# A change to a kernel

A Trainium2 kernel in Tile for eight cores. Each change is traced through the code before it is run; then its result is given, and at the end why.

## The inputs

From the reference program:

~~~python
kernel_name = 'mk_xattn_ffn_d1_seqx_r2_380688'
~~~

The reference program's inputs, by name, type and shape, before any split over the cores:

~~~text
x: bfloat16 [8, 512, 1024]
ctx_512: bfloat16 [8, 512, 256]
L0_ffn_select_weight: bfloat16 [8, 1024, 8]
L0_ffn_select_mean_diff: bfloat16 [8, 1024]
L0_ffn_imp_center: bfloat16 [8]
L0_ffn_imp_slope: bfloat16 [8]
L0_ffn_lora_update: bfloat16 [8, 1024, 8]
L0_ffn_lora_degen: bfloat16 [8, 1024, 8]
L0_ffn_bias_w: bfloat16 [8, 1024]
L0_ffn_debias_w: bfloat16 [8, 1024]
~~~

## The kernel

This version passes the check below.

~~~python
from contextlib import ExitStack
import concourse.bass as bass
from concourse import mybir
from concourse.kernels.custom_comms.operand import get_peer_info
from concourse.libnrt import ArmIdentity
BF = mybir.dt.bfloat16
F32 = mybir.dt.float32
ALU = mybir.AluOpType
ACTF = mybir.ActivationFunctionType
AX = mybir.AxisListType
ET = mybir.EngineType
E = 1024
EPS = 1e-5
SCALE = 1.0 / (32.0 ** 0.5)
KMAX2 = (75.0 / (32.0 * SCALE)) ** 2
NCH = 4
def input_shard_spec():
    s = (("core_a", "core_b", "hbm"), None, None)
    return {"x": s, "ctx_512": s}
def chip(arm):
    base = int(arm) - int(arm) % 8
    by_rank = {a.logical % 8: a.pa for a in (ArmIdentity(base + j, n=512) for j in range(8))}
    return [by_rank[r] for r in range(8)]
def kernel(tc, ins, outs):
    nc = tc.nc
    x, ctx = ins["x"], ins["ctx_512"]
    out = outs[0]
    st = ExitStack()
    const = st.enter_context(tc.sbuf_pool(name="const", bufs=1))
    work = st.enter_context(tc.sbuf_pool(name="work", bufs=3))
    fx = st.enter_context(tc.sbuf_pool(name="fx", bufs=2))
    ptp = st.enter_context(tc.sbuf_pool(name="ptp", bufs=5))
    ps_s = st.enter_context(tc.psum_pool(name="ps_s", bufs=2))
    ps_o = st.enter_context(tc.psum_pool(name="ps_o", bufs=1))
    ps_m = st.enter_context(tc.psum_pool(name="ps_m", bufs=1))
    x_all = const.tile([128, 4, E], BF, name="x_all")
    x_sb = [x_all[:, i, :] for i in range(4)]
    c_sb = const.tile([128, 4, 256], BF, name="c_sb")
    nc.sync.dma_start(out=x_sb[0][:, 0:512], in_=x[0, 0:128, 0:512])
    nc.scalar.dma_start(out=c_sb[:], in_=ctx[0].rearrange("(p c) e -> p c e", p=128))
    nc.sync.dma_start(out=x_sb[0][:, 512:1024], in_=x[0, 0:128, 512:1024])
    for qc in range(1, 4):
        nc.sync.dma_start(out=x_sb[qc], in_=x[0, qc * 128:(qc + 1) * 128, :])
    w_raw = const.tile([128, 8, 4, 16], BF, name="w_raw")
    u_raw = const.tile([128, 8, 4, 16], BF, name="u_raw")
    g_raw = const.tile([128, 8, 4, 16], BF, name="g_raw")
    mdb = const.tile([24, E], BF, name="mdb")
    dgT = const.tile([73, E], BF, name="dgT")
    mdn = const.tile([24, E], BF, name="mdn")
    nc.sync.dma_start(out=mdn[0:8, :], in_=ins["L0_ffn_select_mean_diff"][:, :])
    nc.sync.dma_start(out=mdn[8:16, :], in_=ins["L0_ffn_debias_w"][:, :])
    nc.sync.dma_start(out=mdn[16:24, :], in_=ins["L0_ffn_bias_w"][:, :])
    for t_, nm in ((w_raw, "L0_ffn_select_weight"), (u_raw, "L0_ffn_lora_update"), (g_raw, "L0_ffn_lora_degen")):
        for v in range(4):
            for g in range(2):
                nc.sync.dma_start(
                    out=t_[32 * v:32 * v + 32].rearrange("p n (h g) r -> p (n h) g r", h=2)[:, :, g],
                    in_=ins[nm].ap().rearrange("n (h v g p b) s -> v g p (n h) (b s)", h=2, v=4, g=2, p=32, b=2)[v, g])
    cen_b = const.tile([128, 8], BF, name="cen_b")
    slp_b = const.tile([128, 8], BF, name="slp_b")
    nc.scalar.dma_start(out=cen_b[:], in_=ins["L0_ffn_imp_center"].ap().rearrange("(o n) -> o n", o=1).broadcast_to([128, 8]))
    nc.scalar.dma_start(out=slp_b[:], in_=ins["L0_ffn_imp_slope"].ap().rearrange("(o n) -> o n", o=1).broadcast_to([128, 8]))
    ident = const.tile([128, 128], BF, name="ident")
    nc.gpsimd.memset(ident[:], 1.0)
    nc.gpsimd.affine_select(out=ident[:], in_=ident[:], compare_op=ALU.is_equal, fill=0.0, base=0,
                            pattern=[[-1, 128]], channel_multiplier=1)
    zed = const.tile([128, 512], BF, name="zed")
    nc.vector.memset(zed[:], 0.0)
    kT = const.tile([128, 2, 4, 128], BF, name="kT")
    v_sb = const.tile([128, 4, 8, 33], BF, name="v_sb")
    nc.gpsimd.memset(v_sb[:], 1.0)
    HEAT = 768
    other = [0]
    def transpose(out, in_):
        other[0] += in_.shape[-1] if len(in_.shape) == 2 else 128
        nc.tensor.transpose(out, in_, ident[0:in_.shape[0], 0:in_.shape[0]])
    def matmul(out, n, **kw):
        other[0] += n
        nc.tensor.matmul(out, **kw)
    qT = [const.tile([128, 8, 128], BF, name=f"qT{i}") for i in range(4)]
    mhalf = const.tile([128, 1], F32, name="mhalf")
    nc.gpsimd.memset(mhalf[:], -0.5)
    def rstd(ve):
        rs = work.tile([128, 1], F32, tag="rs", name="rs")
        nc.gpsimd.tensor_tensor(out=rs[:], in0=ve[:], in1=mhalf[:], op=ALU.pow)
        return rs
    def prep_q(c):
        stt = work.tile([128, 2, 6], F32, tag="bst", name="bst")
        for hf in range(2):
            nc.vector.bn_stats(out=stt[:, hf, :], in_=x_sb[c][:, hf * 512:(hf + 1) * 512])
            if c and not hf:
                yield
        mv = work.tile([128, 2], F32, tag="mv", name="mv")
        nc.vector.bn_aggr(out=mv[:], in_=stt[:])
        ve = work.tile([128, 1], F32, tag="ve", name="ve")
        nc.vector.tensor_scalar_add(ve[:], mv[:, 1:2], EPS)
        rs = rstd(ve)
        yield
        q = [None, None]
        def norm(half):
            q[half] = work.tile([128, 4, 4, 32], BF, tag=f"q{half}", name="q")
            nc.vector.tensor_scalar(
                out=q[half][:].rearrange("p g v d -> p v g d"),
                in0=x_sb[c][:, half * 512:(half + 1) * 512].rearrange("p (v g d) -> p v g d", v=4, g=4),
                scalar1=mv[:, 0:1], scalar2=rs[:, 0:1], op0=ALU.subtract, op1=ALU.mult)
        def trans(half):
            pq = ps_m.tile([128, 4, 128], BF, tag="m", name="pq")
            for g in range(4):
                transpose(pq[:, g, :], q[half][:, g].rearrange("p v d -> p (v d)"))
            nc.vector.tensor_copy(qT[c][:, half * 4:half * 4 + 4, :], pq[:])
        norm(0)
        if c == 0:
            yield
        norm(1)
        yield
        if c == 1:
            pq = ps_m.tile([128, 8, 128], BF, tag="m", name="pq")
            for g in range(8):
                transpose(pq[:, g, :], q[g // 4][:, g % 4].rearrange("p v d -> p (v d)"))
            nc.vector.tensor_copy(qT[c][:], pq[:])
            yield
            return
        trans(0)
        yield
        trans(1)
        yield
    pk = [ps_s.tile([128, 4, 128], BF, tag="s", name=f"pk{i}") for i in range(2)]
    def warm(k):
        spot = ps_o.tile([128, 512], F32, tag="o", name="spot")
        for _ in range(k):
            nc.tensor.matmul(spot[:, 0:256], lhsT=zed[:, 0:128], rhs=zed[:, 0:256], start=True, stop=True)
    def prep_k(half):
        for t in range(4):
            nc.tensor.transpose(pk[half][:, t, :], c_sb[:, t, half * 128:(half + 1) * 128], ident[:])
    def copy_k(half, copy):
        copy(kT[:, half], pk[half][:])
    blk4 = const.tile([128, 4], BF, name="blk4")
    ones1 = const.tile([128, 1], BF, name="ones1")
    nc.vector.memset(ones1[:], 1.0)
    ksq = [const.tile([128, 4, 128], BF, name=f"ksq{i}") for i in range(2)]
    unsafe = const.tile([1, 1], mybir.dt.int32, name="unsafe")
    def k_norms():
        nrm = ps_s.tile([128, 2, 4, 4], F32, tag="s", name="nrm")
        for half in range(2):
            for t in range(4):
                nc.tensor.matmul(nrm[:, half, t, :], lhsT=ksq[half][:, t, :], rhs=blk4[:], start=True, stop=True)
        big = work.tile([128, 32], BF, tag="big", name="big")
        nc.vector.tensor_scalar(out=big[:], in0=nrm[:].rearrange("p a b c -> p (a b c)"), scalar1=KMAX2, scalar2=None,
                                op0=ALU.is_gt)
        yield
        cnt = ps_s.tile([1, 32], F32, tag="s", name="cnt")
        nc.tensor.matmul(cnt[:], lhsT=ones1[:], rhs=big[:], start=True, stop=True)
        nc.vector.tensor_reduce(out=unsafe[:], in_=cnt[:], axis=AX.X, op=ALU.max)
        yield
    def exact_attention():
        with tc.For_i(0, 4) as c:
            def xs(c0, w):
                return x_all[:, bass.ds(c, 1), bass.ds(c0, w)].rearrange("p o f -> p (o f)")
            stt = fx.tile([128, 2, 6], F32, tag="bst", name="bst")
            for hf in range(2):
                nc.vector.bn_stats(out=stt[:, hf, :], in_=xs(hf * 512, 512))
            mv = fx.tile([128, 2], F32, tag="mv", name="mv")
            nc.vector.bn_aggr(out=mv[:], in_=stt[:])
            ve = fx.tile([128, 1], F32, tag="ve", name="ve")
            nc.vector.tensor_scalar_add(ve[:], mv[:, 1:2], EPS)
            rs = fx.tile([128, 1], F32, tag="rs", name="rs")
            nc.gpsimd.tensor_tensor(out=rs[:], in0=ve[:], in1=mhalf[:], op=ALU.pow)
            qx = fx.tile([128, 2, 4, 128], BF, tag="qx", name="qx")
            for half in range(2):
                q = fx.tile([128, 4, 4, 32], BF, tag="q", name="q")
                nc.vector.tensor_scalar(
                    out=q[:].rearrange("p g v d -> p v g d"),
                    in0=xs(half * 512, 512).rearrange("p (v g d) -> p v g d", v=4, g=4),
                    scalar1=mv[:, 0:1], scalar2=rs[:, 0:1], op0=ALU.subtract, op1=ALU.mult)
                pq = ps_m.tile([128, 4, 128], BF, tag="m", name="pq")
                for g in range(4):
                    nc.tensor.transpose(pq[:, g, :], q[:, g].rearrange("p v d -> p (v d)"), ident[:])
                nc.vector.tensor_copy(qx[:, half], pq[:])
            with tc.For_i(0, 2) as half:
                ks = fx.tile([128, 512], BF, tag="ks", name="ks")
                nc.vector.tensor_copy(ks[:], kT[:, bass.ds(half, 1)].rearrange("p o c k -> p (o c k)"))
                vs = fx.tile([128, 4, 4, 33], BF, tag="vs", name="vs")
                nc.vector.tensor_copy(vs[:], v_sb[:, :, bass.ds(half * 4, 4), :])
                with tc.For_i(0, 4) as g:
                    qs = fx.tile([128, 128], BF, tag="qs", name="qs")
                    nc.vector.tensor_copy(qs[:], qx[:, bass.ds(half, 1), bass.ds(g, 1)].rearrange("p a b k -> p (a b k)"))
                    for kvl in range(4):
                        b = kvl * 32
                        sx = ps_s.tile([128, 512], F32, tag="s", name="sx")
                        nc.tensor.matmul(sx[:], lhsT=qs[b:b + 32, :], rhs=ks[b:b + 32, :],
                                         start=True, stop=True, tile_position=(b, 0))
                        nm = fx.tile([128, 1], F32, tag="nm", name="nm")
                        nc.vector.tensor_reduce(out=nm[:], in_=sx[:], axis=AX.X, op=ALU.max)
                        nc.vector.tensor_scalar(out=nm[:], in0=nm[:], scalar1=-SCALE, scalar2=None, op0=ALU.mult)
                        px = fx.tile([128, 4, 128], BF, tag="px", name="px")
                        nc.scalar.activation(out=px[:].rearrange("p c k -> p (c k)"), in_=sx[:], func=ACTF.Exp,
                                             scale=SCALE, bias=nm[:, 0:1])
                        pp = ps_m.tile([128, 4, 128], BF, tag="m", name="pp")
                        for t in range(4):
                            nc.tensor.transpose(pp[:, t, :], px[:, t, :], ident[:])
                        pxT = fx.tile([128, 4, 128], BF, tag="pxT", name="pxT")
                        nc.vector.tensor_copy(pxT[:], pp[:])
                        ox = ps_o.tile([128, 33], F32, tag="o", name="ox")
                        for t in range(4):
                            nc.tensor.matmul(ox[:], lhsT=pxT[:, t, :],
                                             rhs=vs[:, t, kvl, :],
                                             start=(t == 0), stop=(t == 3))
                        rx = fx.tile([128, 1], F32, tag="rx", name="rx")
                        nc.vector.reciprocal(rx[:], ox[:, 32:33])
                        xc = xs(half * 512 + g * 32 + kvl * 128, 32)
                        nc.vector.scalar_tensor_tensor(out=xc, in0=ox[:, 0:32], scalar=rx[:, 0:1], in1=xc,
                                                       op0=ALU.mult, op1=ALU.add)
        nc.vector.memset(kT[:], 0.0)
        nc.vector.memset(v_sb[:, :, :, 0:32], 0.0)
    wall = const.tile([128, 8, 8, 17], BF, name="wall")
    cmb = const.tile([128, 8, 17], F32, name="cmb")
    mean1 = const.tile([128, 128], BF, name="mean1")
    nc.gpsimd.memset(mean1[:], 1.0 / E)
    cen_s = const.tile([128, 8], F32, name="cen_s")
    FEAT = dict(h=2, v=4, g=2, p=32, b=2)
    def prep_ffn():
        nc.gpsimd.memset(dgT[64:73, :], 1.0)
        nc.gpsimd.tensor_tensor(out=cen_s[:], in0=cen_b[:], in1=slp_b[:], op=ALU.mult)
        nc.gpsimd.tensor_copy(wall[:, :, :, 0:8].rearrange("p k n s -> p n k s"),
                              w_raw[:].rearrange("p n j (b s) -> p n (j b) s", b=2))
        for hf in range(2):
            nc.vector.tensor_copy(mdb[:, hf * 512:hf * 512 + 512].rearrange("n (g v e) -> n v g e", g=2, v=4),
                                  mdn[:, hf * 512:hf * 512 + 512].rearrange("n (v g e) -> n v g e", g=2, v=4))
        yield
        pm = ps_m.tile([128, 8, 24], BF, tag="m", name="pm")
        mv_ = mdb[:].rearrange("n (j p b) -> n j b p", j=4, b=2)
        for kb in range(8):
            transpose(pm[:, kb, :], mv_[:, kb // 2, kb % 2])
        mdT = const.tile([128, 8, 24], BF, name="mdT")
        nc.vector.tensor_copy(mdT[:], pm[:])
        yield
        nc.gpsimd.tensor_scalar(out=wall[:, :, :, 8], in0=mdT[:, :, 0:8], scalar1=-2.0, scalar2=None, op0=ALU.mult)
        nc.gpsimd.tensor_copy(wall[:, :, :, 9:17].rearrange("p k n s -> p n k s"),
                              u_raw[:].rearrange("p n j (b s) -> p n (j b) s", b=2))
        msk = const.tile([16, 8, 17], F32, name="msk")
        nc.gpsimd.memset(msk[:], -1.0)
        nc.gpsimd.memset(msk[:, :, 8:9], -0.5)
        nc.gpsimd.affine_select(out=msk[:, :, 0:9], in_=msk[:, :, 0:9], compare_op=ALU.is_equal, fill=0.0, base=0,
                                pattern=[[-1, 8], [0, 9]], channel_multiplier=1)
        nc.gpsimd.affine_select(out=msk[:, :, 9:17], in_=msk[:, :, 9:17], compare_op=ALU.is_equal, fill=0.0, base=-8,
                                pattern=[[-1, 8], [0, 8]], channel_multiplier=1)
        ones16 = const.tile([16, 128], F32, name="ones16")
        nc.gpsimd.memset(ones16[:], 1.0)
        yield
        gal = const.tile([128, 8, 8, 9], BF, name="gal")
        nc.gpsimd.tensor_copy(gal[:, :, :, 0:8].rearrange("p k n h -> p n k h"),
                              g_raw[:].rearrange("p n j (b h) -> p n (j b) h", b=2))
        nc.gpsimd.tensor_copy(gal[:, :, :, 8], mdT[:, :, 16:24])
        yield
        wk = [const.tile([128, 4 >> i, 136], F32 if i < 2 else BF, name=f"wk{i}") for i in range(3)]
        wv8 = wall[:].rearrange("p k n s -> p k (n s)")
        for i in range(3):
            a, m = (wv8, 4) if i == 0 else (wk[i - 1], 4 >> i)
            nc.gpsimd.tensor_tensor(out=wk[i][:], in0=a[:, 0:m], in1=a[:, m:2 * m], op=ALU.add)
        pc = ps_m.tile([16, 8, 17], F32, tag="m", name="pc")
        for kb in range(8):
            matmul(pc[:].rearrange("p n s -> p (n s)"), 136, lhsT=mdT[:, kb, 0:16],
                             rhs=wall[:, kb].rearrange("p n s -> p (n s)"), start=(kb == 0), stop=(kb == 7))
            if kb == 3:
                yield
        cm = const.tile([16, 8, 17], F32, name="cm")
        nc.vector.tensor_tensor(out=cm[:], in0=pc[:], in1=msk[:], op=ALU.mult)
        yield
        dv_ = dgT[0:72, :].rearrange("r (h v g p b) -> r h g b v p", **FEAT)
        def degen(hf):
            pd = ps_m.tile([72, 4, 128], BF, tag="m", name="pd")
            for kk in range(4):
                transpose(pd[:, kk, :], gal[:, hf * 4 + kk].rearrange("p n h -> p (n h)"))
            for g in range(2):
                nc.vector.tensor_copy(dv_[:, hf, g], pd[:, g * 2:g * 2 + 2].rearrange("r b (v p) -> r b v p", v=4))
        degen(0)
        yield
        degen(1)
        yield
        pcs = ps_m.tile([128, 136], F32, tag="m", name="pcs")
        nc.tensor.matmul(pcs[:], lhsT=mean1[:], rhs=wk[2][:, 0], start=True, stop=True)
        wm = const.tile([128, 136], BF, name="wm")
        nc.vector.tensor_copy(wm[:], pcs[:])
        for hf in range(2):
            wv = wall[:, hf * 4:hf * 4 + 4].rearrange("p k n s -> p k (n s)")
            nc.gpsimd.tensor_tensor(out=wv, in0=wv, in1=wm[:].unsqueeze(1).broadcast_to([128, 4, 136]),
                                    op=ALU.subtract)
        yield
        pb = ps_m.tile([128, 136], F32, tag="m", name="pb")
        nc.tensor.matmul(pb[:], lhsT=ones16[:], rhs=cm[:].rearrange("p n s -> p (n s)"), start=True, stop=True)
        nc.vector.tensor_copy(cmb[:].rearrange("p n s -> p (n s)"), pb[:])
        yield
    prio = const.tile([128, 8], F32, name="prio")
    nc.gpsimd.iota(prio[:], pattern=[[-1, 8]], base=8, channel_multiplier=0, allow_small_or_imprecise_dtypes=True)
    prn = [const.tile([128, 8, 18], F32, name=f"prn{ci}") for ci in range(NCH)]
    for ci in range(NCH):
        nc.vector.memset(prn[ci][:, :, 17:18], 1.0)
    x2 = [const.tile([128, E], BF, name=f"x2_{ci}") for ci in range(NCH)]
    xT = [const.tile([128, 8, 128], BF, name=f"xT{ci}") for ci in range(NCH)]
    PIECES = [[(0, E)], [(0, E)], [(0, 512), (512, 512)], [(c0, 256) for c0 in range(0, E, 256)]]
    SEM0 = [0, 1, 2, 4]
    gat = [[const.tile([128, 8, w], BF, name=f"gat{ci}_{c0}") for c0, w in PIECES[ci]] for ci in range(NCH)]
    bst2 = [const.tile([128, 4, 6], F32, name=f"bst2_{ci}") for ci in range(NCH)]
    class Round:
        def __init__(self, ci, half, gp, left):
            self.ci, self.half, self.gp, self.left, self.po = ci, half, gp, left, None
            self.closing = half == 1 and gp == 1
    def heads():
        for ci in range(NCH):
            for half in range(2):
                for gp in range(2):
                    r = Round(ci, half, gp, 8)
                    for gi in range(2):
                        for kvl in range(4):
                            yield ci, r, half, gp * 2 + gi, kvl
    def qk_exp(hs):
        sc = ps_s.tile([128, 3, 4, 128], F32, tag="s", name="sc")
        fill, other[0] = HEAT - other[0], 0
        if fill < 128:
            other[0] = min(-fill, 384)
        for f0 in range(0, fill if fill >= 128 else 0, 512):
            w = min(fill - f0, 512)
            nc.tensor.matmul(sc[:, f0 // 512].rearrange("p t k -> p (t k)")[:, 0:w], lhsT=zed[:, 0:128],
                             rhs=zed[:, 0:w], start=True, stop=True)
        for t in range(4):
            for i, (ci, r, half, g, kvl) in enumerate(hs):
                b = kvl * 32
                nc.tensor.matmul(sc[:, i, t], lhsT=kT[b:b + 32, half, t, :],
                                 rhs=qT[ci][b:b + 32, half * 4 + g], start=True, stop=True, tile_position=(b, 0))
        pt = ptp.tile([128, 3, 4, 128], BF, tag="pt", name="pt")
        n = len(hs)
        nc.scalar.activation(out=pt[:, 0:n].rearrange("p a b c -> p (a b c)"),
                             in_=sc[:, 0:n].rearrange("p a b c -> p (a b c)"), func=ACTF.Exp, scale=SCALE)
        while pre:
            pre.pop(0)()
        return pt
    def fv(r):
        j = r.half * 2 + r.gp
        return x2[r.ci][:, j * 256:j * 256 + 256]
    def natural(ap, c0, w):
        v0, h0 = c0 % 512 // 128, c0 // 512
        return ap.rearrange("p (h g v e) -> p h v g e", h=2, g=2, v=4)[:, h0, v0:v0 + w // 128]
    def pv(hd, pt):
        ci, r, half, g, kvl = hd
        if r.po is None:
            r.po = ps_o.tile([128, 8, 33], F32, tag="o", name="po")
        for t in range(4):
            nc.tensor.matmul(r.po[:, kvl * 2 + g % 2, :], lhsT=pt[:, t, :],
                             rhs=v_sb[:, t, half * 4 + kvl, :], start=(t == 0), stop=(t == 3))
        r.left -= 1
        if r.left:
            return
        rc = work.tile([128, 8], F32, tag="rc", name="rc")
        nc.vector.reciprocal(rc[:], r.po[:, :, 32])
        on = work.tile([128, 8, 32], F32, tag="on", name="on")
        nc.vector.tensor_tensor(out=on[:], in0=r.po[:, :, 0:32],
                                in1=rc[:].unsqueeze(2).broadcast_to([128, 8, 32]), op=ALU.mult)
        eng = nc.vector if r.closing else nc.gpsimd
        eng.tensor_tensor(out=fv(r).rearrange("p (k e) -> p k e", k=4),
                          in0=x_sb[ci][:, half * 512:half * 512 + 512].rearrange("p (k g e) -> p k g e", k=4, g=2)[:, :, r.gp],
                          in1=on[:].rearrange("p (k g) d -> p k (g d)", g=2), op=ALU.add)
    def stats(r):
        nc.vector.bn_stats(out=bst2[r.ci][:, r.half * 2 + r.gp, :], in_=fv(r))
    def turn(*rr):
        n = 2 * len(rr)
        ptr = pst([128, n, 128], BF, "ptr")
        for i in range(n):
            xv = fv(rr[i // 2]).rearrange("t (p b) -> t b p", b=2)
            transpose(ptr[:, i, :], xv[:, i % 2])
        j = (rr[0].half * 2 + rr[0].gp) * 2
        if tail[0]:
            yield
        nc.vector.tensor_copy(xT[rr[0].ci][:, j:j + n], ptr[:])
        yield
    tail = [False]
    spare = [False]
    pre = []
    turns = [0]
    def pst(shape, dt, name):
        turns[0] += spare[0]
        if turns[0] % 3:
            return ps_s.tile(shape, dt, tag="s", name=name)
        return ps_m.tile(shape, dt, tag="m", name=name)
    def ffn(ci, cc):
        mv = work.tile([128, 2], F32, tag="mv2", name="mv2")
        nc.vector.bn_aggr(out=mv[:], in_=bst2[ci][:])
        ve = work.tile([128, 1], F32, tag="ve2", name="ve2")
        nc.vector.tensor_scalar_add(ve[:], mv[:, 1:2], EPS)
        rs = rstd(ve)
        if tail[0]:
            yield
        sm = work.tile([128, 3], F32, tag="sm", name="sm")
        nc.gpsimd.tensor_scalar(out=sm[:, 0:1], in0=rs[:], scalar1=-1.0, scalar2=None, op0=ALU.mult)
        nc.gpsimd.tensor_scalar(out=sm[:, 1:2], in0=rs[:], scalar1=1.0, scalar2=None, op0=ALU.add)
        nc.gpsimd.tensor_tensor(out=sm[:, 2:3], in0=rs[:], in1=mv[:, 0:1], op=ALU.mult)
        hh = work.tile([128, 1], F32, tag="hh", name="hh")
        nc.vector.reciprocal(hh[:], ve[:])
        nc.vector.tensor_scalar(out=hh[:], in0=hh[:], scalar1=-E * EPS, scalar2=float(E), op0=ALU.mult, op1=ALU.add)
        yield
        pr = pst([128, 8, 17], F32, "pr")
        for kb in range(8):
            matmul(pr[:].rearrange("p n s -> p (n s)"), 136, lhsT=xT[ci][:, kb],
                             rhs=wall[:, kb].rearrange("p n s -> p (n s)"), start=(kb == 0), stop=(kb == 7))
            if kb == 3 and not tail[0]:
                yield
        df = work.tile([128, 8, 8], F32, tag="df", name="df")
        den = work.tile([128, 8], F32, tag="den", name="den")
        num = work.tile([128, 8], F32, tag="num", name="num")
        nc.vector.scalar_tensor_tensor(out=prn[ci][:, :, 0:17], in0=pr[:], scalar=rs[:, 0:1], in1=cmb[:],
                                       op0=ALU.mult, op1=ALU.add)
        nc.vector.tensor_scalar_add(den[:], prn[ci][:, :, 8], hh[:, 0:1])
        nc.vector.tensor_tensor(out=df[:], in0=prn[ci][:, :, 0:8], in1=prn[ci][:, :, 0:8], op=ALU.mult)
        nc.vector.reciprocal(den[:], den[:])
        nc.vector.tensor_reduce(out=num[:], in_=df[:], axis=AX.X, op=ALU.add)
        nc.vector.tensor_tensor(out=den[:], in0=den[:], in1=slp_b[:], op=ALU.mult)
        nc.vector.tensor_tensor(out=num[:], in0=num[:], in1=den[:], op=ALU.mult)
        nc.vector.tensor_tensor(out=num[:], in0=num[:], in1=cen_s[:], op=ALU.subtract)
        ez = work.tile([128, 8], F32, tag="ez", name="ez")
        def expz():
            nc.scalar.activation(out=ez[:], in_=num[:], func=ACTF.Exp, scale=-1.0)
        if tail[0]:
            expz()
        else:
            pre.append(expz)
        yield
        dd = work.tile([128, 8], F32, tag="dd", name="dd")
        nc.vector.tensor_scalar_add(dd[:], ez[:], 1.0)
        dm = work.tile([128, 1], F32, tag="dm", name="dm")
        nc.vector.tensor_reduce(out=dm[:], in_=dd[:], axis=AX.X, op=ALU.min)
        oh = work.tile([128, 8], F32, tag="oh", name="oh")
        nc.vector.scalar_tensor_tensor(out=oh[:], in0=dd[:], scalar=dm[:, 0:1], in1=prio[:],
                                       op0=ALU.is_equal, op1=ALU.mult)
        gm = work.tile([128, 1], F32, tag="gm", name="gm")
        nc.vector.reciprocal(gm[:], dm[:])
        cm = work.tile([128, 1], F32, tag="cm", name="cm")
        nc.vector.tensor_reduce(out=cm[:], in_=oh[:], axis=AX.X, op=ALU.max)
        z = work.tile([128, 73], BF, tag="z", name="z")
        nc.vector.tensor_scalar(out=z[:, 72:73], in0=gm[:], scalar1=-1.0, scalar2=sm[:, 2:3], op0=ALU.add, op1=ALU.mult)
        nc.vector.tensor_scalar(out=oh[:], in0=oh[:], scalar1=cm[:, 0:1], scalar2=gm[:, 0:1],
                                op0=ALU.is_equal, op1=ALU.mult)
        nc.vector.tensor_tensor(out=z[:, 0:72].rearrange("p (n s) -> p n s", s=9), in0=prn[ci][:, :, 9:18],
                                in1=oh[:].unsqueeze(2).broadcast_to([128, 8, 9]), op=ALU.mult)
        x_scale = work.tile([128, 1], F32, tag="xsc", name="x_scale")
        nc.vector.tensor_scalar(out=x_scale[:], in0=gm[:], scalar1=sm[:, 0:1], scalar2=sm[:, 1:2], op0=ALU.mult, op1=ALU.add)
        if ci == NCH - 1:
            xs = work.tile([128, 256], F32, tag="xs", name="xs")
            nc.vector.tensor_scalar(out=xs[:].rearrange("p (v g e) -> p v g e", g=2, e=64), in0=natural(x2[ci][:], 0, 256),
                                    scalar1=x_scale[:, 0:1], scalar2=None, op0=ALU.mult)
        yield
        pz = pst([73, 128], BF, "pz")
        transpose(pz[:], z[:])
        zT = work.tile([73, 128], BF, tag="zT", name="zT")
        nc.vector.tensor_copy(zT[:], pz[:])
        yield
        for pi, (c0, w) in enumerate(PIECES[ci]):
            y = gat[ci][pi]
            for c1 in range(0, w, 512):
                w1 = min(w, 512)
                cs = c0 + c1
                pf = pst([128, w1], F32, "pf")
                matmul(pf[:], w1 // 2, lhsT=zT[:], rhs=dgT[:, cs:cs + w1], start=True, stop=True)
                if ci == NCH - 1 and pi == 0:
                    nc.vector.tensor_tensor(out=y[:, 0, :], in0=pf[:], in1=xs[:], op=ALU.add)
                    continue
                yv = y[:, 0, c1:c1 + w1].rearrange("p (v g e) -> p v g e", g=2, e=64)
                pv_ = pf[:].rearrange("p (v g e) -> p v g e", g=2, e=64)
                for g in range(2):
                    nc.vector.scalar_tensor_tensor(out=yv[:, :, g], in0=natural(x2[ci][:], cs, w1)[:, :, g],
                                                   scalar=x_scale[:, 0:1], in1=pv_[:, :, g], op0=ALU.mult, op1=ALU.add)
                if c1 + 512 < w:
                    yield
            sem = cc.sems[SEM0[ci] + pi]
            for arm in tc.SwitchCoreId([ET.Pool], n=256):
                rank = arm.logical % 8
                pas = chip(arm)
                if rank == 0:
                    cc.wait_entry_barrier(synchronizes=[y[:, 1:8, :]])
                    cc.wait_inc(sem, sum(get_peer_info(pas[r], pas[0]).peer_dma_mask.bit_count()
                                         for r in range(1, 8)), acquire=[y[:, 1:8, :]])
                else:
                    p = get_peer_info(arm.pa, pas[0])
                    cc.remote_dma(y[:, rank, :], y[:, 0, :], remote_sem=sem, pid=p.peer_pid,
                                  routing_id=p.peer_routing_id, dma_engine_mask=p.peer_dma_mask)
            if ci < NCH - 1:
                for arm in tc.SwitchCoreId([ET.SP], n=256):
                    if arm.logical % 8 == 0:
                        nc.sync.dma_start(out=out[:, ci * 128:ci * 128 + 128, c0:c0 + w].rearrange("r t f -> t r f"),
                                          in_=y[:])
            yield
        if ci == NCH - 1:
            for arm in tc.SwitchCoreId([ET.SP], n=256):
                if arm.logical % 8 == 0:
                    for pi, (c0, w) in enumerate(PIECES[ci]):
                        nc.sync.dma_start(out=out[0, ci * 128:ci * 128 + 128, c0:c0 + w], in_=gat[ci][pi][:, 0, :])
                    for pi, (c0, w) in enumerate(PIECES[ci]):
                        nc.sync.dma_start(
                            out=out[1:8, ci * 128:ci * 128 + 128, c0:c0 + w].rearrange("r t f -> t r f"),
                            in_=gat[ci][pi][:, 1:8, :])
    with tc.collective(replica_groups=[list(range(8))], shared_outs=[g[:, 1:8, :] for gs in gat for g in gs],
                       sems=8) as cc:
        A, B, C = 0, 1, 2
        sched = {}
        def plan(gen, k0, *when):
            for dk, slot in when:
                sched.setdefault((k0 + dk, slot), []).append(gen)
        def run(k, slot):
            for gen in sched.pop((k, slot), []):
                next(gen, None)
        man = tc.manual_schedule(engines={ET.PE, ET.Activation, ET.DVE, ET.Pool})
        man.__enter__()
        pq0 = prep_q(0)
        next(pq0)
        nc.vector.tensor_reduce(out=blk4[:], in_=ident[:].rearrange("p (k d) -> p k d", d=32), axis=AX.X, op=ALU.max)
        warm(13)
        prep_k(0)
        prep_k(1)
        warm(4)
        for hf in range(2):
            nc.scalar.activation(out=ksq[hf][:], in_=pk[hf][:], func=ACTF.Square)
        copy_k(1, nc.scalar.copy)
        copy_k(0, nc.vector.tensor_copy)
        nc.gpsimd.tensor_copy(v_sb[:, :, :, 0:32], c_sb[:].rearrange("p c (k d) -> p c k d", d=32))
        kn = k_norms()
        next(pq0)
        next(kn)
        warm(4)
        next(pq0)
        next(kn)
        next(pq0)
        warm(3)
        flag = nc.values_load(unsafe[0:1, 0:1], min_val=0, max_val=128)
        with tc.If(flag > 0, preferred_fallthrough_block=False):
            exact_attention()
        plan(pq0, 1, (0, C))
        plan(prep_q(1), 0, (1, B), (1, C), (2, C), (3, C))
        plan(prep_ffn(), 0, (1, B), (2, C), (3, B), (3, C), (4, B), (4, C), (5, C), (6, C), (7, B), (8, B))
        plan(prep_q(2), 8, (-4, C), (-3, B), (2, C), (4, B), (8, B))
        plan(prep_q(3), 16, (-1, B), (1, C), (2, C), (4, B), (8, B))
        hs = list(heads())
        todo = []
        pts = []
        def after(h):
            nonlocal first, last_turn
            k, slot = (h + 1) // 4 + 1 - (h % 4 == 3), B if h % 4 == 1 else C
            r = hs[h][1] if h >= 0 else None
            if slot == C:
                if r is not None and r.left == 0:
                    j = r.half * 2 + r.gp
                    if h == len(hs) - 1:
                        last_turn = turn(r)
                        next(last_turn)
                    elif j == 0:
                        first = r
                    elif j == 1:
                        plan(turn(first, r), k + 1, (2, C) if r.ci == 0 else (0, C))
                    elif j == 2:
                        first = r
                        if r.ci == NCH - 1:
                            plan(turn(r), k + 1, (0, C))
                    else:
                        plan(turn(first, r), k + 1, (0, B))
                    if r.closing:
                        stats(r)
                    else:
                        todo.append((k + 1, r))
                if k and k % 8 == 0 and k < 32:
                    plan(ffn(k // 8 - 1, cc), k, (1, B), (2, B), (3, B), (4, C), (6, B),
                         (6, C), (7, B) if k == 24 else (7, C), (8, C), (8, C))
            run(k, slot)
            if slot == C:
                while todo and todo[0][0] <= k:
                    stats(todo.pop(0)[1])
        first = last_turn = None
        done = 0
        tiles = [hs[i:i + 3] for i in range(0, len(hs), 3)]
        for i in range(len(tiles) + 1):
            if i < len(tiles):
                pts.append(qk_exp(tiles[i]))
                spare[0] = i == len(tiles) - 1
            if i == 0:
                run(0, B)
                run(0, C)
                warm(5)
                continue
            if i == 1:
                warm(2)
            n = 0
            while done < (3 * i - 3 if i < len(tiles) else len(hs)) and n < (4 if i < len(tiles) else 16):
                tail[0] = done >= len(hs) - 4
                pv(hs[done], pts[done // 3][:, done % 3])
                if done % 2:
                    after(done)
                done += 1
                n += 1
                if done % 8 == 0 and i < len(tiles):
                    break
        for key in sorted(sched):
            run(*key)
        end = ffn(NCH - 1, cc)
        next(end)
        next(last_turn)
        for _ in end:
            pass
        man.__exit__(None, None, None)
    st.close()
~~~

## The check

Each version is built for the chip and then run in the instruction-level simulator with its race detector on. The run must end, and the outputs must be finite and agree with the reference within bounds. A version can fail by a data race, a semaphore race, a deadlock, NaN or inf, wrong values, a read of memory that it has not written, or a refusal by the build. The simulator fills memory that was never written with NaN and refuses most reads of bytes that still belong to an earlier tile. Tile gives a tile its slot at its first write; tiles of one tag take their slots in the order in which the code first writes them, while other ready work may be reordered; a deadlock over slots is found when the kernel is built.

## Change 1, to the kernel above

~~~diff
--- before.py
+++ after.py
@@ -72,8 +72,8 @@
     HEAT = 768
     other = [0]
     def transpose(out, in_):
-        other[0] += in_.shape[-1] if len(in_.shape) == 2 else 128
-        nc.tensor.transpose(out, in_, ident[0:in_.shape[0], 0:in_.shape[0]])
+        other[0] += in_.shape[0]
+        nc.tensor.transpose(out, in_, ident[:])
     def matmul(out, n, **kw):
         other[0] += n
         nc.tensor.matmul(out, **kw)
@@ -230,7 +230,7 @@
         pm = ps_m.tile([128, 8, 24], BF, tag="m", name="pm")
         mv_ = mdb[:].rearrange("n (j p b) -> n j b p", j=4, b=2)
         for kb in range(8):
-            transpose(pm[:, kb, :], mv_[:, kb // 2, kb % 2])
+            nc.tensor.transpose(pm[:, kb, :], mv_[:, kb // 2, kb % 2], ident[0:24, 0:24])
         mdT = const.tile([128, 8, 24], BF, name="mdT")
         nc.vector.tensor_copy(mdT[:], pm[:])
         yield
@@ -316,8 +316,6 @@
     def qk_exp(hs):
         sc = ps_s.tile([128, 3, 4, 128], F32, tag="s", name="sc")
         fill, other[0] = HEAT - other[0], 0
-        if fill < 128:
-            other[0] = min(-fill, 384)
         for f0 in range(0, fill if fill >= 128 else 0, 512):
             w = min(fill - f0, 512)
             nc.tensor.matmul(sc[:, f0 // 512].rearrange("p t k -> p (t k)")[:, 0:w], lhsT=zed[:, 0:128],
@@ -532,7 +530,7 @@
         with tc.If(flag > 0, preferred_fallthrough_block=False):
             exact_attention()
         plan(pq0, 1, (0, C))
-        plan(prep_q(1), 0, (1, B), (1, C), (2, C), (3, C))
+        plan(prep_q(1), 0, (1, B), (1, C), (2, C), (4, C))
         plan(prep_ffn(), 0, (1, B), (2, C), (3, B), (3, C), (4, B), (4, C), (5, C), (6, C), (7, B), (8, B))
         plan(prep_q(2), 8, (-4, C), (-3, B), (2, C), (4, B), (8, B))
         plan(prep_q(3), 16, (-1, B), (1, C), (2, C), (4, B), (8, B))
~~~

### Trace

1. The diff in order.
   - `transpose`: the `other[0]` count becomes `in_.shape[0]`, and the identity operand becomes the full `ident[:]`.
   - `prep_ffn`: the eight `pm` transposes (PSUM tag "m") call `nc.tensor.transpose` directly with `ident[0:24, 0:24]` and are no longer counted.
   - `qk_exp`: the carry `other[0] = min(-fill, 384)` goes; this touches the heat matmuls into `sc`, tag "s".
   - `plan(prep_q(1), ...)`: the fourth entry moves from (3, C) to (4, C); this touches `pq` (tag "m"), `qT[1]` and their place among other generators.

2. Does any remaining caller of `transpose` hand in fewer than 128 partitions? `q[half][:, g]` is [128, 128], `gal[...]` is [128, 72], `xv[:, i%2]` is [128, 128], and `z` is [128, 73]. All contract over 128 partitions, so the old slice was already [128, 128]. `mdb` has 24 rows and now gets its own [24, 24] slice, giving the out shape [128, 24]. The operands are unchanged in effect.

3. Can the new counts push a heat matmul outside `sc`? `other[0]` now starts from 0 and only grows, so `fill` is at most 768. That gives f0 = 0 with w = 512 and f0 = 512 with w = 256, in the first two of three banks. With fill = 640, w is 512 then 128; with fill below 128 the range is empty. The real QK matmuls follow with `start=True` and overwrite. The old carry could give up to 895, so the new range is smaller. This is only timing.

4. When does (4, C) run? In `after(h)`, h = 13 gives k = 14//4+1 = 4, slot B; h = 15 gives 16//4+1-1 = 4, slot C. The driver loop: i=2 does heads 0-2, i=3 does 3-5, i=4 does 6-7 and breaks at 8, i=5 does 8-11, i=6 does 12-14, i=7 does 15 and breaks at 16. So (4, B) falls in i=6 and (4, C) in i=7.

5. Is `qT[1]` still written before its first read? Chunk 1 begins at head 32, which lies in tile 10 (heads 30-32), issued at i=10. `prep_q(1)` advances four times: first stats; second stats and `rstd`; both norms; then `pq`, eight transposes and the copy to `qT[c]`. The fourth comes at i=7, before i=10. The order of production holds.

6. Who else uses tag "m" around (4, C)? `ps_m` has `bufs=1`. `prep_ffn` steps: (1,B) copies; (2,C) `pm`; (3,B) masks; (3,C) `gal`, no PSUM; (4,B) `wk` and `pc`, matmuls kb 0..3, then `if kb == 3: yield`; (4,C) kb 4..7 and `cm`. So between (4,B) and (4,C) `pc` holds the only "m" slot with its accumulation half done.

7. In which order do the generators at (4, C) run? `plan` appends, `prep_q(1)` is planned before `prep_ffn`, and `prep_q(2)` third with 8-4 = 4. `run` walks that list, so `prep_q(1)` emits its eight `pq` transposes first, then `prep_ffn` emits `pc` matmuls kb 4..7 and the `cm` multiply. Formerly, at (3, C), its partner emitted only `gal` copies on Pool, and `pm` was already copied out.

8. Can `pq` get a slot? Its first write needs the release of `pc`. That release needs every accessor of `pc`, the last being `nc.vector.tensor_tensor(out=cm[:], in0=pc[:], ...)` on DVE. That read needs kb 7, which stands on PE behind the `pq` transposes. `man = tc.manual_schedule(engines={ET.PE, ...})` encloses all of this, so the written PE order is kept. DVE has the same inversion: the `pq` copy stands before the `cm` multiply. The chain closes: `pq` transpose, `pc` release, `cm`, kb 4..7, `pq` transpose.

9. Could another slot break the cycle? The eight banks are 6 for "s" (two tiles of 3 banks), 1 for "o" and 1 for "m"; `pq` asks for [128, 8, 128] bf16, 2048 bytes, exactly the one "m" bank. No spare slot exists. The later step of `prep_q(2)` at (4, C) is only a `bn_stats`, and is not part of the cycle.

10. Weighing: the identity, the heat count and the `qT[1]` order are harmless. The slot cycle depends on written order alone and so is met on every schedule, when the build places slots. The forecast is a deadlock over the "m" slot between `pq` of `prep_q(1)` and the half-accumulated `pc`.

Verdict before the run: it deadlocks (chance of passing: 4 in 100).

### Result

The version deadlocked.

~~~text
concourse.bass_interp.DeadlockException: Deadlock detected!
Tile pq_747 (needed by I-748, InstMatmult from kernel.py::76) is waiting for a slot of tag 'm' of pool 'ps_m' (bufs=1); all of that tag's slots are held by pc_713.
If the tiles on a line above must be live at the same time, raise bufs= for their tag or give some of them another tag.
Core 0, ins I-749, InstMatmult from kernel.py::76 deadlocked waiting for instruction I-748, InstMatmult from kernel.py::76 to start in instruction I-749
Core 0, ins I-750, InstMatmult from kernel.py::76 deadlocked waiting for instruction I-749, InstMatmult from kernel.py::76 to start in instruction I-750
~~~

## Trying a fix

Step 8 found this: at (4, C) `pq_747` needs the one "m" slot that `pc_713` holds half accumulated, so transpose I-748 blocks PE. The repair puts kb 4..7 and `cm` first; planning `prep_ffn` before `prep_q(1)` does so and keeps the (4, C) entry.

~~~diff
--- before.py
+++ after.py
@@ -531,6 +531,6 @@
             exact_attention()
         plan(pq0, 1, (0, C))
+        plan(prep_ffn(), 0, (1, B), (2, C), (3, B), (3, C), (4, B), (4, C), (5, C), (6, C), (7, B), (8, B))
         plan(prep_q(1), 0, (1, B), (1, C), (2, C), (4, C))
-        plan(prep_ffn(), 0, (1, B), (2, C), (3, B), (3, C), (4, B), (4, C), (5, C), (6, C), (7, B), (8, B))
         plan(prep_q(2), 8, (-4, C), (-3, B), (2, C), (4, B), (8, B))
         plan(prep_q(3), 16, (-1, B), (1, C), (2, C), (4, B), (8, B))
~~~

At (4, C) the last read of `pc` now precedes `pq` on PE and DVE, so the slot is released; the next "m" tile comes at (5, C). The swap also reverses (1, B) and (2, C), where the two generators share no data and `pm` is copied out in its own step. `qT[1]` is still written at i=7, before i=10. The remaining risk is small: a second fault that the deadlock hid. Chance of passing: 94 in 100.

The patched version passed the check.

The run confirms that planning `prep_ffn` first cures the slot deadlock for the check; a chip run was not made. On PE it is the last writes of `pc`, kb 4..7, that now stand before the `pq` transposes; its only read, the `cm` multiply, is on DVE, where it now stands before the `pq` copy. No order beyond the need is added at (4, C), and the move to (4, C) stays. The reversed order at (1, B) and (2, C) comes along and was not tested alone. By the code, (5, C), after `cm` and still before i=10, would also serve; no run tried it.

## Why change 1 failed

With one slot, another tile's first write waits for the last access of the open tile. The rule is that no access of the open tile may itself have to wait for that first write, through a dependency or through the kept order of an engine. Here kb 4..7 stood behind the `pq` transposes on PE, and `cm` needs kb 7. Before the change, (3, C) protected these lines: `prep_ffn` there copies only `gal`, and `pm` had been evacuated at (2, C).

On a chip. The build stops while the instructions are being ordered, so no program exists and nothing reaches a chip.

The trace in hindsight. Steps 6 to 8 decided it: the yield inside the `pc` accumulation, the append order in `plan`, and the written order on PE. The patched version keeps the full `ident[:]`, the 24-row slice and the dropped carry, so its pass bears out in the simulator that steps 2 and 3 rightly cleared them. It also keeps the (4, C) entry, which agrees with step 5: that slot is early enough for `qT[1]`, and only the order within it was at fault. Step 8 takes it from the name `tc.manual_schedule` and its engine set that the written PE order is kept, which neither the printed code nor the check's text states; the deadlock bears it out, since with freedom to reorder kb 4 to 7 could have gone first.

To carry over. When a step of one generator moves to another slot of a hand-ordered schedule, list which tiles of its tag are open between yields there and which generator runs first. With `bufs=1`, a tile left half accumulated across a yield makes the next tile of that tag wait for its last access, and that wait never ends if a remaining access stands behind the waiting instruction on an engine kept in written order.
